# A change to a kernel

A Trainium2 kernel in raw Bass. Each change is traced through the code before it is run; then its result is given, and at the end why.

## The inputs

From the reference program:

~~~python
kernel_name = 'mk_gps_d2_gnn_r16_e6b60b'
~~~

The reference program's inputs, by name, type and shape:

~~~text
x: float32 [6250, 256]
src: int32 [100000]
dst: int32 [100000]
edge_attr_10: float32 [100000, 10]
edge_attr_4: float32 [100000, 4]
L0_gnn_W1: float32 [256, 1024]
L0_gnn_b1: float32 [1024]
L0_gnn_gamma: float32 [1024]
L0_gnn_beta: float32 [1024]
L0_gnn_W2: float32 [1024, 256]
L0_gnn_b2: float32 [256]
L0_mix_w_norm1: float32 [256]
L0_mix_w_qkv: float32 [256, 768]
L0_mix_w_out: float32 [256, 256]
L0_mix_b_out: float32 [256]
L0_mix_w_norm2: float32 [256]
L0_ffn_router_w1: float32 [256, 128]
L0_ffn_router_b1: float32 [128]
L0_ffn_router_w2: float32 [128, 6]
L0_ffn_router_b2: float32 [6]
L0_ffn_expert_w1: float32 [6, 256, 256]
L0_ffn_expert_b1: float32 [6, 256]
L0_ffn_expert_w2: float32 [6, 256, 256]
L0_ffn_expert_b2: float32 [6, 256]
L0_ffn_expert_w3: float32 [6, 256, 256]
L0_ffn_expert_b3: float32 [6, 256]
L1_gnn_w_00_0: float32 [64, 64]
L1_gnn_w_11_0: float32 [64, 64]
L1_gnn_w_01_1: float32 [64, 64]
L1_gnn_w_10_1: float32 [64, 64]
L1_gnn_fc_w1: float32 [10, 64]
L1_gnn_fc_w2: float32 [64, 1]
L1_mix_Wqkv: float32 [1536, 256]
L1_mix_Wout: float32 [256, 512]
L1_mix_bout: float32 [256]
L1_ffn_Wr: float32 [256, 8]
L1_ffn_br: float32 [8]
L1_ffn_W1: float32 [8, 256, 512]
L1_ffn_b1: float32 [8, 512]
L1_ffn_W2: float32 [8, 512, 256]
L1_ffn_b2: float32 [8, 256]
L1_ffn_gamma: float32 [256]
L1_ffn_beta: float32 [256]
~~~

## The kernel

This version passes the check below. Parts that the changes do not touch are left out, as marked.

~~~python
import math
from contextlib import ExitStack
import concourse.bass as bass
from concourse import mybir
F32 = mybir.dt.float32
I32 = mybir.dt.int32
U32 = mybir.dt.uint32
ALU = mybir.AluOpType
ACT = mybir.ActivationFunctionType
AX = mybir.AxisListType.X
ds = bass.ds
N, D, E = 6250, 256, 100000
P = 128
TN = 125
# ... lines 15 to 26 left out
HID = 1024
# ... lines 28 to 31 left out
NE1, F1 = 8, 512
# ... lines 33 to 53 left out
        self.sem, self.names, self.at = sem, names, 0
    def done(self, ins, name):
        assert self.names[self.at % len(self.names)] == name, (self.names, self.at, name)
        self.at += 1
        ins.then_inc(self.sem, 1)
    def wait(self, eng, i, name):
        value = i * len(self.names) + self.names.index(name) + 1
        if not isinstance(value, int) or value > 0:
            eng.wait_ge(self.sem, value)
# ... lines 63 to 70 left out
    def wait(self, eng, u, h):
        value = 16 * self.per * (h + 1)
        if not isinstance(value, int) or value > 0:
            eng.wait_ge(self.sems[u], value)
def pipeline(eng, n, stages, unroll=2, loop=True):
    deepest = max(lag for _, lag in stages)
    steps = n + deepest
    first = deepest + unroll
    def one(s, k=None):
# ... lines 80 to 86 left out
    if turns < 2 or not loop:
        first, turns = steps, 0
# ... lines 89 to 96 left out
def gps_kernel(nc, A, out):
    top = ExitStack()
    sem_names = iter(range(10000))
    def sem(name):
        return top.enter_context(nc.semaphore(f"{name}_{next(sem_names)}"))
# ... lines 102 to 113 left out
        def sb(self, name, shape, dt=F32):
            return self.ctx.enter_context(nc.sbuf_tensor(f"{self.name}_{name}", shape, dt))
        def sem(self, name):
            self.sems.append(nc.alloc_semaphore(name=f"{self.name}_{name}"))
            return self.sems[-1]
# ... lines 119 to 122 left out
    def sb(name, shape, dt=F32):
        return top.enter_context(nc.sbuf_tensor(name, shape, dt))
    def scratch(name, shape, dt=F32):
# ... lines 126 to 132 left out
    with top:
        ps = top.enter_context(nc.psum_tensor("ps", [P, 8, 512], F32))
# ... lines 135 to 153 left out
        gin_scale = layer0.enter_context(nc.sbuf_tensor("gin_scale", [P, HC], F32))
        gin_bias = layer0.enter_context(nc.sbuf_tensor("gin_bias", [P, HC], F32))
        hid = layer0.enter_context(nc.sbuf_tensor("gin_hid", [P, 2, HC, BN], F32))
# ... lines 157 to 160 left out
        NT, full = 2 * NB, 96
# ... lines 162 to 224 left out
        with Phase("p0") as ph:
# ... lines 226 to 254 left out
            with nc.Block() as block:
                @block.sync
                def _(e):
                    def load_x(b):
                        x_in.start_rows(e, xin[:, PIECES[b], :], spread(A["x"])[:, PIECES[b], :], b)
                    def store_xn(b):
                        e.wait_ge(s_normed, PIECES[b].stop)
                        for part in (slice(0, CUT), slice(CUT, TN)):
                            e.dma_start(spread(xn_d[0:N, :])[part, PIECES[b], :], xn[part, PIECES[b], :]).then_inc(xn_out, 16)
# ... lines 264 to 316 left out
                def _(e):
                    for b, at in enumerate(PIECES):
                        shifted.wait(e, b, "shift")
                        for k in range(at.start, at.stop):
                            e.activation(xn[:, k, :], xin[:, k, :], ACT.Identity,
                                         bias=shift[:, k:k + 1], scale=rs[:, 0, k:k + 1]).then_inc(s_normed, 1)
# ... lines 323 to 329 left out
                    def step(ins):
                        chained(e, ins, s_v, box)
# ... lines 332 to 390 left out
        with Phase("p3f") as ph:
# ... lines 392 to 402 left out
            with nc.Block() as block:
                @block.sync
                def _(e):
                    some = e.value_load(flag0[0:1, 0:1], min_val=0, max_val=E)
                    with e.If(some > 0):
                        e.wait_ge(s_lft, 3)
                        e.dma_start(left_d, lft[:, :]).then_inc(s_own, 16)
                        e.dma_start(rows[:, :, :], xn_d[0:N, :].rearrange("(t p) f -> p t f", p=TN)).then_inc(s_own, 16)
# ... lines 411 to 415 left out
                def _(e):
                    some = e.value_load(flag0[0:1, 0:1], min_val=0, max_val=E)
                    with e.If(some > 0):
                        with e.Fori(0, NTILE) as g:
                            e.tensor_copy(now[:, :], idx[:, ds(g, 1)]).then_inc(s_idx, 1)
# ... lines 421 to 435 left out
                            e.sem_inc(s_held["PE"], 1)
# ... lines 437 to 444 left out
                def _(e):
                    some = e.value_load(flag0[0:1, 0:1], min_val=0, max_val=E)
                    with e.If(some > 0):
# ... lines 448 to 453 left out
                        with e.Fori(0, NTILE) as g:
                            e.memset(start[:, :], -float(TN)).then_inc(s_chain, 1)
                            with e.Fori(0, NT) as w:
# ... lines 457 to 459 left out
                                e.tensor_scalar(off[:, :], lft[:, ds(g, 1)], start[:, 0:1], None,
                                                ALU.subtract).then_inc(s_chain, 1)
# ... lines 462 to 471 left out
        NCH, NV = -(-NTILE // P), P // UU
# ... lines 473 to 504 left out
        with Phase("g1") as ph:
            GB, HR, SR, LEAD, AR = 12, 7, 2, 10, 4
# ... lines 507 to 510 left out
            w1 = ph.sb("w1", [P, DC, HID])
# ... lines 512 to 568 left out
            s_w, s_w1, s_c, s_z, s_d, s_v, s_bn, s_ws, s_set, s_var, s_inv, s_parts, s_wz, s_wm = (
                ph.sem(n) for n in ("w", "w1", "c", "z", "d", "v", "bn", "ws", "set", "var", "inv", "parts", "wz", "wm"))
# ... lines 571 to 600 left out
            s_m, s_one, s_eps = ph.sem("m"), ph.sem("one"), ph.sem("eps")
# ... lines 602 to 620 left out
            silu = ph.steps("silu", "silu")
# ... lines 622 to 655 left out
            with nc.Block() as block:
                @block.sync
                def _(e):
# ... lines 659 to 699 left out
                    def load_rest(i):
# ... lines 701 to 711 left out
                        e.dma_start(w1[:, :, :], chunked(A["L0_gnn_W1"])).then_inc(s_w1, 16)
# ... lines 713 to 742 left out
                def _(e):
# ... lines 744 to 781 left out
                    def root(i):
# ... lines 783 to 786 left out
                        roots.done(e.activation(rr[:, i % AR:i % AR + 1], ss[:, i % AR:i % AR + 1], ACT.Sqrt,
                                                bias=eps[0:TN, 0:1], scale=1.0 / D), "root")
                    def one_plus(i):
                        inverse.wait(e, i, "inv")
                        fin.wait(e, i - 1, "gh")
                        gate.done(e.activation(gw[:, :], wn2[:, :], ACT.Identity, bias=ones[0:TN, 0:1],
                                               scale=rr[:, i % AR:i % AR + 1]), "g")
# ... lines 794 to 826 left out
                def _(e):
# ... lines 828 to 856 left out
                        def step(ins):
                            chained(e, ins, s_split, turns)
# ... lines 859 to 904 left out
                        joined.done(e.tensor_tensor(to, to, ps[:, 2, 0:DC * HEAVY].rearrange("p (c n) -> p c n", c=DC), ALU.add), "add")
# ... lines 906 to 1004 left out
                    def radial(i):
# ... lines 1006 to 1009 left out
                        silu.wait(e, i, "silu")
# ... lines 1011 to 1014 left out
                        rads.done(e.tensor_reduce(rad[:, i * UU:(i + 1) * UU], hwr[:, :, :], AX, ALU.add), "sum")
# ... lines 1016 to 1046 left out
                    def step(ins):
                        chained(e, ins, s_v, box)
# ... lines 1049 to 1057 left out
                    step(e.tensor_tensor(gin_bias[:, :], beta, hmv[:, :, 0], ALU.subtract))
                @block.tensor
                def _(e):
# ... lines 1061 to 1154 left out
                    def product(i):
                        zs.wait(e, i, "qz")
                        if i == ALONE:
                            silu.wait(e, NV - 1, "silu")
# ... lines 1159 to 1165 left out
                    def turn_weights(i):
# ... lines 1167 to 1170 left out
                        for k, m in enumerate(ORDER):
# ... lines 1172 to 1180 left out
                    def hidden_of(i):
# ... lines 1182 to 1185 left out
                        silu.wait(e, i - 1, "silu")
# ... lines 1187 to 1192 left out
                    def turn_h(i):
                        own_in.wait(e, i % SR, i // SR)
                        formed.wait(e, i - 1, "h")
                        if i == 0:
                            xcopy.wait(e, NB - 1, "T")
                            acts.wait(e, NB - 1, "rq")
                            e.wait_ge(s_w1, 16)
# ... lines 1200 to 1205 left out
                    def project_up(q):
                        def stage(i):
# ... lines 1208 to 1211 left out
                            for k in range(2):
                                f = (2 * q + k) * P
                                for c in range(DC):
                                    mm = e.matmul(ps[:, 5 + n % 2, k * BN:(k + 1) * BN], w1[:, c, f:f + P],
# ... lines 1216 to 1218 left out
                    timeline(LAST_STEP,
# ... lines 1220 to 1223 left out
                             (MIX, [(mix_out, 3), (mix_turn, 1)]), (NEAR, [(product, 13), (denominators, 8)]),
                             (FAR, [(far(product), 14), (far(denominators), 8)]),
                             *((UPQ[q], [(project_up(q), 0)]) for q in (3, 2, 1, 0)), (UPS, [(turn_h, 0)]),
# ... lines 1227 to 1244 stand in the diff
                self.st = ph.sb(f"{name}_st", [TN, bufs, tiles, 6])
                self.mv = ph.sb(f"{name}_mv", [TN, bufs, tiles, 2]) if mv is None else mv
                self.pre = ph.sb(f"{name}_pre", [TN, bufs, tiles])
# ... lines 1248 to 1268 left out
            def scaled(self, e, u, t, dst, src):
                return e.tensor_scalar(dst, src, self.mv[:, u, t, 0:1], self.rs[:, u, t:t + 1],
                                       ALU.subtract, ALU.mult)
# ... lines 1272 to 1291 left out
        gates = layer0.enter_context(nc.sbuf_tensor("gates", [TN, NT, 2], F32))
# ... lines 1293 to 1295 left out
        XB = 4
        xr = layer0.enter_context(nc.sbuf_tensor("job_in", [P, XB, 2, RW], F32))
        x_in = Landing([sem(f"job_in{u}") for u in range(XB)])
        def load_job(e, j):
            at = e.value_load(job_row[0:1, j:j + 1], min_val=0, max_val=NE0 * CAP + (NPADS - NE0 - 1) * JOB)
            return lambda: x_in.start(e.dma_start(xr[:, j % XB, :, :],
                                                  jobs_d[ds(at, JOB), :].rearrange("(t p) f -> p t f", t=2)), j % XB)
        with Phase("p5") as ph:
# ... lines 1304 to 1313 left out
            before = ph.sb("before", [TN, TN])
            token = ph.sb("token", [TN, NT])
            rank = ph.sb("rank", [TN, NE0])
            region = ph.sb("region", [P, NE0])
            upto = ph.sb("upto", [P, NE0, NE0])
            lg = ph.sb("lg", [TN, NT, NE0])
            prob = ph.sb("prob", [TN, NT, NE0])
            keys = ph.sb("keys", [TN, NT, NE0])
            big = ph.sb("big", [TN, NT])
            best = ph.sb("best", [TN, 2, NT])
            meta = ph.sb("meta", [TN, NT, 2])
            second = ph.sb("second", [TN, NT])
            picks = ph.sb("picks", [TN, 2, NT, NE0])
            chosen = ph.sb("chosen", [TN, 2, NT, NE0])
# ... lines 1328 to 1364 left out
            copied = ph.steps("copied", "cols")
# ... lines 1366 to 1379 left out
            for b, (lo, hi) in enumerate(BATCHES):
# ... lines 1381 to 1383 left out
            assert list(SEND.values()) == list(range(4 * NB))
# ... lines 1385 to 1389 left out
            def pad_rows(e, at, b):
                rows = jobs_d[ds(at, JOB), :].rearrange("(t p) f -> p t f", t=2)
                e.dma_start(rows[:, :, 0:D], blank[:, :, :]).then_inc(s_pad, 16)
                e.dma_start(rows[:, :, D:RW], pad[:, b, :, :]).then_inc(s_pad, 16)
            def pad_tails(e, experts):
                e.wait_ge(s_ending, 2)
                for x in experts:
                    at = e.value_load(tail[0:1, x:x + 1], min_val=0, max_val=NE0 * CAP - JOB)
                    e.dma_start(jobs_d[ds(at, JOB), :].rearrange("(p t) f -> p t f", t=2),
# ... lines 1399 to 1401 left out
            with nc.Block() as block:
                @block.sync
                def _(e):
# ... lines 1405 to 1411 left out
                    for i in range(NB):
# ... lines 1413 to 1420 left out
                        if i >= 2:
                            down.wait(e, i - 2, "rows")
                            h_in.start(e.dma_start(hid[:, slot(i), :, :].rearrange("p c n -> p (c n)"),
                                                   h1_d[ds(ORDER5[i], 1), :, :].rearrange("b p n -> (b p) n")), slot(i))
# ... lines 1425 to 1436 left out
                def _(e):
                    def bn_relu(half):
                        def stage(i):
                            if i >= 2:
                                h_in.wait(e, slot(i), (i - 2) // 2)
                            for c in range(HC // 2 * half, HC // 2 * (half + 1)):
                                relu.done(e.activation(hid[:, slot(i), c, :], hid[:, slot(i), c, :], ACT.Relu,
                                                       bias=gin_bias[:, c:c + 1], scale=gin_scale[:, c:c + 1]), str(c))
                        return stage
                    def copy(i):
                        turn.wait(e, i, "turn")
                        rhid.wait(e, i - 2, "rh")
                        copied.done(e.activation(f1T[:, i % 2, :, :],
                                                 ps[:, 2, 0:2 * BN].rearrange("p (c n) -> p c n", c=DC),
                                                 ACT.Copy), "cols")
                    def router_relu(i):
# ... lines 1453 to 1456 left out
                        ract.done(e.activation(rh[:, i % 2, :], ps[:, 3, 0:BN], ACT.Relu, bias=rb1[:, 0:1]), "relu")
# ... lines 1458 to 1466 left out
                    e.activation(ending.rearrange("p (a f) -> p a f", f=RW // 3),
                                 ones[:, 0:RW // 3].unsqueeze(1).broadcast_to([P, NE0 * 2 * 3, RW // 3]),
                                 ACT.Copy, scale=0.0).then_inc(s_ending, 1)
                    e.wait_ge(s_k, 3)
                    e.wait_ge(s_ending, 1)
                    e.activation(endings[:, :, :, D], pad[:, 0:NE0, :, 0], ACT.Copy).then_inc(s_ending, 1)
# ... lines 1473 to 1475 left out
                def _(e):
# ... lines 1477 to 1489 left out
                    def turned(i):
                        ln.norm.wait(e, i, "f1")
                        copied.wait(e, i - 1, "cols")
# ... lines 1493 to 1498 left out
                    def router(i):
                        if i == 0:
                            e.wait_ge(s_w, 80)
                        copied.wait(e, i, "cols")
# ... lines 1503 to 1560 left out
                def _(e):
                    box = [0]
                    def step(ins):
                        chained(e, ins, s_v, box)
# ... lines 1565 to 1611 left out
                    def pick(k, at, n, to):
                        ranks = rank[:, :].unsqueeze(1).broadcast_to([TN, n, NE0])
# ... lines 1614 to 1697 left out
        with Phase("p6") as ph:
            WB, YB, ZB, AB = 3, 4, 4, 4
            wj = ph.sb("wj", [P, WB, WW])
            flat = hid[:, :, :, :].rearrange("p u c n -> p (u c n)")
# ... lines 1702 to 1715 left out
            copied = ph.steps("copied", "x")
            up = [ph.steps(n, "mm") for n in ("a", "b", "c")]
# ... lines 1718 to 1720 left out
            first = ph.steps("first", "g1", "a")
# ... lines 1722 to 1733 left out
            with nc.Block() as block:
# ... lines 1735 to 1754 left out
                def _(e):
# ... lines 1756 to 1769 left out
                    def normed(m):
# ... lines 1771 to 1773 left out
                        for t in range(2):
                            for name, to, x in (("s", xm[:, r, t, 0:MUL], acc[:, r, t, 0:MUL]),
                                                ("v", xm[:, r, t, MUL:D].rearrange("p (m i) -> p i m", m=3),
                                                 acc[:, r, t, MUL:D].rearrange("p (i m) -> p i m", m=3))):
                                ln.norm.done(e.activation(to, x, ACT.Identity, bias=shift[:, r, t:t + 1],
                                                          scale=ln.rs[:, i, t:t + 1]), f"{name}{t}")
                    def gate_first(m):
                        z_in.wait(e, m % ZB, m // ZB)
                        gated.done(e.activation(acc[:, m % AB, 0, :], z[:, m % ZB, 0, 0, :], ACT.Copy,
                                                scale=gates[:, 2 * ORDER5[m], 0:1]), "g0")
# ... lines 1784 to 1789 left out
                def _(e):
                    def turn_x(j, u, h):
                        x_in.wait(e, j % XB, j // XB)
                        copied.wait(e, j - 1, "x")
# ... lines 1794 to 1798 left out
                    def layer(k, src):
                        def stage(j, u, h):
                            if k == 0:
                                weights.wait(e, j, "w")
                                copied.wait(e, j, "x")
                            else:
                                act[k - 1].wait(e, j, "c1")
                            act[k].wait(e, j - 2, "c1")
# ... lines 1807 to 1813 left out
                    def layer_c(j, u, h):
                        act[1].wait(e, j, "c1")
# ... lines 1816 to 1824 left out
                def _(e):
# ... lines 1826 to 1833 left out
                    def first_gate(m):
# ... lines 1835 to 1839 left out
                        first.wait(e, m, "g1")
# ... lines 1841 to 1845 left out
                def _(e):
# ... lines 1847 to 1865 left out
                    def mix(m):
                        r = m % AB
                        for t in range(2):
                            first.wait(e, m, "a")
# ... lines 1870 to 1892 left out
        def edge_sums(e, bank, rows, hotw, w=WIN, at=0):
# ... lines 1894 to 1903 left out
        def sums_of(bank, w=WIN, at=0):
            at = at + (copies(4 * w) - 1) * 4 * w
            return ps[:, bank, at:at + SL * w].rearrange("p (k n) -> p k n", k=SL)
        with Phase("p8f") as ph:
# ... lines 1908 to 1931 left out
            s_pad, s_eT, s_ec, s_hid, s_silu, s_w, s_wz = (ph.sem(n) for n in ("pad", "eT", "ec", "hid", "silu", "w", "wz"))
            with nc.Block() as block:
                @block.sync
                def _(e):
                    some = e.value_load(flag0[0:1, 0:1], min_val=0, max_val=E)
                    with e.If(some > 0):
# ... lines 1938 to 1945 left out
                        with e.Fori(0, NT) as i:
                            e.dma_start(x2, tile_of(xm_d[0:N, :], i)).then_inc(s_x2, 16)
                            e.wait_ge(s_y, 1)
                            e.sem_clear(s_y)
                            e.dma_start(tile_of(xm_d[N:2 * N, :], i), x2).then_inc(s_st, 16)
# ... lines 1951 to 1953 left out
                def _(e):
                    some = e.value_load(flag0[0:1, 0:1], min_val=0, max_val=E)
                    with e.If(some > 0):
                        e.memset(w1b[:, :, :], 0.0).then_inc(s_wz, 1)
                        e.wait_ge(s_pad, 32)
                        with e.Fori(0, NG) as g:
                            e.tensor_copy(now[:, :], idx[:, ds(g * 2, 2)]).then_inc(s_idx, 1)
                            e.wait_ge(s_idx, 1)
                            for j in range(2):
                                e.indirect_dma_start(got[:, j, :], None, xm_d[0:N, :], bass.IndirectOffsetOnAxis(
                                    ap=now[:, j:j + 1], axis=0)).then_inc(s_rows, 16)
                            e.dma_start(emb[:, :, :], emb_d[ds(g * (2 * P), 2 * P), :].rearrange("(j p) f -> p j f", p=P))\
# ... lines 1966 to 1974 left out
                def _(e):
                    some = e.value_load(flag0[0:1, 0:1], min_val=0, max_val=E)
                    with e.If(some > 0):
                        with e.Fori(0, NG) as g:
                            e.wait_ge(s_eT, 1)
                            e.activation(embT[:, :], ps[0:2 * K1, 2, 0:P], ACT.Copy).then_inc(s_ec, 1)
                            e.wait_ge(s_hid, 1)
                            e.activation(hs, ps[:, 3, 0:2 * C1].rearrange("p (j c) -> p j c", j=2), ACT.Silu,
                                         scale=K1 ** -0.5).then_inc(s_silu, 1)
# ... lines 1984 to 1986 left out
                def _(e):
                    some = e.value_load(flag0[0:1, 0:1], min_val=0, max_val=E)
# ... lines 1989 to 1992 left out
                            e.sem_inc(s_held["PE"], 1)
# ... lines 1994 to 2011 left out
                def _(e):
                    some = e.value_load(flag0[0:1, 0:1], min_val=0, max_val=E)
                    wt = wts[:, 0:NTILE, :].rearrange("p (g j) k -> p g j k", j=2)
                    with e.If(some > 0):
                        e.memset(msg[:, :, :], 0.0).then_inc(s_l, 1)
                        e.wait_ge(s_l, 16 * 4 + 1)
                        with e.Fori(0, NG) as g:
# ... lines 2019 to 2021 left out
                            e.tensor_reduce(rad[:, :], hwr, AX, ALU.add).then_inc(s_w, 1)
# ... lines 2023 to 2025 left out
                            e.tensor_tensor(wr[:, :, :], wt[:, ds(g, 1), :, :].rearrange("p g j k -> p (g j) k"),
# ... lines 2027 to 2029 left out
                            with e.Fori(0, NW) as w:
# ... lines 2031 to 2033 left out
                                e.tensor_scalar(off[:, :], left[:, ds(g, 1), :].rearrange("p g j -> p (g j)"),
                                                start[:, 0:1], None, ALU.subtract).then_inc(s_chain, 1)
# ... lines 2036 to 2041 left out
                                to = msg[:, :, ds(w * WIN, WIN)]
# ... lines 2043 to 2047 left out
                        with e.Fori(0, NT) as i:
                            e.tensor_copy(mt[:, :, :], msg[:, :, ds(i * TN, TN)]).then_inc(s_mt, 1)
                            e.wait_ge(s_x2, i * 16 + 16)
                            e.wait_ge(s_mm, i + 1)
                            e.tensor_copy(off[0:TN, 0:1], xm_root[:, ds(i, 1)]).then_inc(s_half, 1)
# ... lines 2053 to 2057 left out
        rwt = sb("rwt", [P, DC, NE1])
        br = sb("br", [1, NE1])
        s_head = sem("head")
        with Phase("g2") as ph:
            GB, HR, LEAD, FIRST = 13, 7, 5, 0
            XI, XB, XR, FR = 5, 4, 8, 4
# ... lines 2064 to 2100 left out
            f3 = ph.sb("f3", [TN, FR, D])
            f3T = ph.sb("f3T", [P, FR, DC, TN])
# ... lines 2103 to 2111 left out
            silu = ph.steps("silu", "silu")
# ... lines 2113 to 2124 left out
            sizes = ph.steps("sizes", "sum", "mean", "prod")
# ... lines 2126 to 2132 left out
            f_out, t_out = (Landing([sem(f"{n}{u}") for u in range(FR)]) for n in ("fo", "to"))
# ... lines 2134 to 2139 left out
            copied = ph.steps("copied", "c0", "c1")
            GROUPS = every(FIRST, 1, NG)
            UNITS = [(n, v) for n in range(1, NCH) for v in range(NV)]
            RAD = [FIRST + 4 + P // 2 * (n - 1) + 13 * v // 4 for n, v in UNITS]
            CHUNKS = [RAD[NV * n + NV - 1] for n in range(NCH - 1)]
# ... lines 2145 to 2151 left out
            ZERO = [b if b < RB else P9[b - RB] + 5 for b in range(NT)]
            for b in range(RB, NT):
                assert ZERO[b] < FIRST + OPENS[b - 1] // 2 + LEAD + 2, b
            assert sorted(ZERO) == ZERO
            PAIRS = [P9[b] for b in range(1, NT, 2)]
            F3 = [P9[b | 1] + 12 + 3 * (b % 2) for b in range(NT)]
            LAST_STEP = P9[-1] + 26
            XT, KB, V, DOTS = 4, 3, 5, 6
            ROWS, TURN, FREE = 3, 5, (0, 1, 4, 6)
            ALONE = -(-(MIX[0] + 10 - FIRST) // 4) * 4
            assert WINS[ALONE - 1] <= 36
            ADDS = [GROUPS[g] + LEAD + (2 if g >= ALONE else 3 - g % 2) for g in range(NG)]
            def last_of(g):
                return g if g >= ALONE else g | 1
            def bank_of(g):
                return (FREE[g % 4], 0) if g >= ALONE else (g // 2 % 2, g % 2 * D)
            BEFORE = [max((last_of(k) for k in range(g) if bank_of(k)[0] == bank_of(g)[0] and last_of(k) < g), default=-1)
# ... lines 2169 to 2171 left out
            with nc.Block() as block:
                @block.sync
                def _(e):
# ... lines 2175 to 2192 left out
                    off = e.value_load(own_row[0:1, 0:1], min_val=0, max_val=N)
                    def load_rest(i):
                        e.dma_start(wq[:, :, :], chunked(A["L1_mix_Wq"])).then_inc(s_c, 16)
                        e.dma_start(wo[:, :, :], chunked(A["L1_mix_WoutT"])).then_inc(s_c, 16)
                        e.dma_start(f3[:, 0, :], A["L1_mix_bout"].partition_broadcast(TN)).then_inc(s_c, 16)
                        e.dma_start(rwt[:, :, :], chunked(A["L1_ffn_Wr"])).then_inc(s_head, 16)
                        e.dma_start(br[:, :], A["L1_ffn_br"].rearrange("(a n) -> a n", a=1)).then_inc(s_head, 16)
                    def load(i):
# ... lines 2201 to 2209 left out
                        x_in.start(e.dma_start(x2[:, i % XI, :], xm_d[ds(off + i * TN, TN), :]), i % XI)
# ... lines 2211 to 2213 left out
                    def store_f3(i):
                        ln.norm.wait(e, i, "f")
                        f_out.start(e.dma_start(tile_of(f3_d, i), f3[:, i % FR, :]), i % FR)
                    def store_f3T(i):
                        copied.wait(e, i, "c1")
                        t_out.start(e.dma_start(f3T_d[i], f3T[:, i % FR, :, :].rearrange("p c n -> p (c n)")), i % FR)
                    timeline(LAST_STEP, (CHUNKS[:-1], [(lambda i: load_emb(i + 2), 2)]), (KV, [(store_kT, 4), (load_kv, 0)]), ([FIRST], [(load_rest, 0)]),
                             (P9, [(load, 0), (store_x3, 6)]), (F3, [(store_f3, 1), (store_f3T, 6)]))
                @block.gpsimd
                def _(e):
                    def gather(g):
                        summed.wait(e, g - GB, "sums")
                        e.sem_inc(s_held["Pool"], 1)
                        for j in range(2):
                            landed.start(e.indirect_dma_start(
                                got[:, 2 * (g % GB) + j, :], None, xm_d[0:N, :],
# ... lines 2230 to 2232 left out
                def _(e):
                    def zero(b):
# ... lines 2235 to 2237 left out
                        for part in (*pads, to):
                            ins = e.activation(part, iota[:, 0:1].unsqueeze(2).broadcast_to([P, SL, part.shape[2]]), ACT.Copy)
                        blank.done(ins, "zero")
                    def square(i):
                        sizes.wait(e, i - 1, "sum")
                        dots.wait(e, i - 2, "dots")
                        for q, bank, to, name, copy in ((0, KB, k1, "k", "raw"), (H1, V, v1, "v", "copy")):
# ... lines 2245 to 2247 left out
                            squares.done(e.activation(to[:, i % 2, :], ps[0:TN, bank, :], ACT.Copy), copy)
# ... lines 2249 to 2252 left out
                    def deviations(i):
                        ln.stats.wait(e, 2 * i + 1, "pre")
                        ln.norm.wait(e, 2 * i + 1 - XR, "f")
                        at = slice(2 * i % XR, 2 * i % XR + 2)
                        spread_of.done(e.activation(ln.rs[:, at, 0], ln.pre[:, at, 0], ACT.Sqrt), "dev")
                    def copy(i):
# ... lines 2259 to 2265 stand in the diff
                        ready.wait(e, g, "hot")
                        scaled.wait(e, n - 1, "wr")
                        summed.wait(e, g - HR, "sums")
                        w = WINS[g]
                        for m in range(4):
                            ins = e.activation(hotw[:, u, 1, m * w:(m + 1) * w], hot[:, u, 1, 0:w], ACT.Copy,
                                               scale=chunk(n)[:, k, m:m + 1])
                        ready1.done(ins, "hotw")
                    def copy_emb(i):
                        eturn.wait(e, i, "turn")
                        hidden.wait(e, i - 2, "hid")
                        ecopy.done(e.activation(embT[:, i % 2, :], ps[0:UU * K1, 2, 0:P], ACT.Copy), "embT")
                    def do_silu(i):
                        hidden.wait(e, i, "hid")
                        rads.wait(e, i - 2, "mul")
                        silu.done(e.activation(hs[:, i % 2, :, :],
                                               ps[:, 7, 0:UU * C1].rearrange("p (u c) -> p u c", u=UU),
                                               ACT.Silu, scale=K1 ** -0.5), "silu")
                    timeline(LAST_STEP, (GROUPS, [(weigh, 3)]), (RAD, [(do_silu, 7), (copy_emb, 3)]), (ZERO, [(zero, 0)]),
                             (KV, [(square, 7), (roots, 10)]), (PAIRS, [(deviations, 9)]), (F3, [(copy, 4)]))
                @block.vector
                def _(e):
                    e.memset(w1b[:, :, :], 0.0).then_inc(s_wz, 1)
                    def mask(i):
                        e.memset(same[:, :], 0.0).then_inc(s_z, 1)
                        e.wait_ge(s_z, 1)
                        for q in range(2):
                            qs = slice(q * HD1, (q + 1) * HD1)
                            e.memset(same[qs, qs], 1.0 / N).then_inc(s_z, 1)
                    def centre(i):
                        e.wait_ge(s_w, 16)
                        heads = wkv[:, :, :].rearrange("p c (h d) -> p (c h) d", d=HD1)
                        e.tensor_reduce(means[:, :], heads, AX, ALU.add).then_inc(s_p, 1)
# ... lines 2299 to 2312 left out
                    def radial(i):
# ... lines 2314 to 2317 left out
                        silu.wait(e, i, "silu")
# ... lines 2319 to 2322 left out
                        n, v = UNITS[i]
                        if v == 0:
                            rturn.wait(e, n - 2, "T")
                        rads.done(e.tensor_reduce(rad[:, v * UU:(v + 1) * UU], hwr[:, :, :], AX, ALU.add), "sum")
# ... lines 2327 to 2333 left out
                    places = [e.alloc_register(f"g2_place{k}") for k in range(4)]
                    def accumulate(g):
                        if g % 4 == 0:
                            k = min(4, NG - g)
                            e.reg_load(places[0:k], base[0:1, g:g + k])
                        at = e.snap(places[g % 4], min_val=0, max_val=RING1 - 1)
# ... lines 2340 to 2345 left out
                        to = ring[:, :, ds(at, w)]
                        added.done(e.tensor_tensor(to, to, sums_of(bank_of(g)[0], w, bank_of(g)[1]), ALU.add), "add")
# ... lines 2348 to 2357 left out
                    def size(i):
# ... lines 2359 to 2361 left out
                        sizes.done(e.tensor_reduce(ms[:, u, :], sq[:, :, :], AX, ALU.add), "sum")
                        sizes.wait(e, i, "sum")
                        sizes.done(e.tensor_scalar(ms[:, u, :], ms[:, u, :], 1.0 / HD1, 1e-5, ALU.mult, ALU.add), "mean")
                        sizes.wait(e, i, "mean")
# ... lines 2366 to 2390 left out
                    def add_bias(i):
                        if i == 0:
                            e.wait_ge(s_c, 48)
                            e.tensor_copy(bout[:, 0:MUL], f3[:, 0, 0:MUL]).then_inc(s_b, 1)
                            e.tensor_copy(by_part(bout[:, MUL:D]), by_vector(f3[:, 0, MUL:D])).then_inc(s_b, 1)
# ... lines 2396 to 2412 left out
                    def f3_of(i):
                        if i % 2 == 0:
                            at = slice(i % XR, i % XR + 2)
# ... lines 2416 to 2418 left out
                        turn.wait(e, i - FR, "turn")
                        f_out.wait(e, i % FR, i // FR - 1)
                        ln.norm.done(ln.scaled(e, i % XR, 0, f3[:, i % FR, :], x3[:, i % XR, :]), "f")
                    timeline(LAST_STEP, (ADDS[0::2], [(lambda i: accumulate(2 * i), 0)]), (ADDS[1::2], [(lambda i: accumulate(2 * i + 1), 0)]), ([P9[b] for b in FOLD], [(fold, 3)]),
                             (RAD, [(radial, 9)]), (CHUNKS, [(scale_weights, 12)]), (GROUPS, [(make_hot, 1)]), ([FIRST], [(centre, 1)]), ([FIRST + 8], [(mask, 0)]),
                             (KV, [(scale_k, 11), (size, 8), (copy_k, 3)]),
                             (MIX, [(mix_masked, 0), (mix_inner, 2), (mix_outer, 4)]),
                             (F3, [(f3_of, 0)]), (P9, [(x3_of, 5), (add_bias, 3)]))
                @block.tensor
                def _(e):
# ... lines 2429 to 2435 left out
                    def turn_emb(i):
                        n, v = UNITS[i]
# ... lines 2438 to 2446 left out
                    def hidden_of(i):
# ... lines 2448 to 2450 left out
                        silu.wait(e, i - 1, "silu")
# ... lines 2452 to 2469 left out
                    def products(i):
                        kn.wait(e, i, "k")
                        squares.wait(e, i, "copy")
                        for j in range(IC):
                            js = slice(j * P, (j + 1) * P)
# ... lines 2475 to 2491 left out
                    def product(i):
# ... lines 2493 to 2501 left out
                            folded.wait(e, FOLD.index(i), "pad")
                        for k in range(SL):
                            mm = e.matmul(to[:, FILLED[k]], ring[:, k, cols(i)], wm[:, k, FILLED[k]], start=False, stop=(k == SL - 1))
# ... lines 2505 to 2513 stand in the diff
                             (KV, [(products, 13), (project, 5), (turn_k, 2)]), (MIX, [(mix_wo, 1), (mix_wq, 3)]), (F3, [(turned, 3)]),
                             (P9, [(product, 4)]))
        with Phase("p11") as ph:
            FC = F1 // P
            w1 = ph.sb("w1", [P, 2, DC, F1])
            w2 = ph.sb("w2", [P, 2, FC, D])
            b1 = ph.sb("b1", [P, 2, FC])
            bias = ph.sb("bias", [TN, D])
            gamma = ph.sb("gamma", [TN, D])
            beta = ph.sb("beta", [TN, D])
            gates = ph.sb("gates", [P, 2])
            b2 = ph.sb("b2", [1, 2, D])
# ... lines 2526 to 2538 stand in the diff
            gate = flat[0:1, at + 3 * NE1 + 6:at + 3 * NE1 + 8]
            chosen = ph.sb("chosen", [1, 2], I32)
            f3T = ph.sb("f3T", [P, 2, 2, DC * TN])
            hid = ph.sb("hid", [P, 2, 2, FC, BN])
            f3 = ph.sb("f3", [TN, 2, 2, D])
# ... lines 2544 to 2551 left out
            sums = ph.steps("sums", "bias", "z")
            ln = RowNorm(ph, "ln", ("n0", "n1"))
            fin = ph.steps("fin", "beta", "gamma", "out")
            with nc.Block() as block:
                @block.sync
                def _(e):
                    for landing, n in ((x_out, XR), (f_out, FR), (t_out, FR)):
                        for u in range(n):
                            landing.wait(e, u, (NT - 1 - u) // n)
                    def load_columns(i, u, h):
                        up.wait(e, i - 2, BANKS[-1])
                        c_in.start(e.dma_start(f3T[:, u, :, :], f3T_d[ds(i * 2, 2), :, :].rearrange("t p n -> p t n")), u)
                    def load_rows(i, u, h):
                        sums.wait(e, i - 2, "bias")
                        f_in.start(e.dma_start(f3[:, u, :, :], rows_of(f3_d, i)), u)
                        fin.wait(e, i - 2, "beta")
                        x_in.start(e.dma_start(x3[:, u, :, :], rows_of(x3_d, i)), u)
                    def store(i, u, h):
                        fin.wait(e, i, "out")
                        y_out.start(e.dma_start(rows_of(out, i), y[:, u, :, :]), u)
# ... lines 2572 to 2581 stand in the diff
                    load_columns(1, 1, 0)
                    for k in range(2):
                        e.dma_start(w2[:, k, :, :], A["L1_ffn_W2"][ds(x[k], 1), :, :]
                                    .rearrange("e (c p) n -> p (e c) n", p=P)).then_inc(s_w2, 16)
                        e.dma_start(b2[:, k, :], A["L1_ffn_b2"][ds(x[k], 1), :]).then_inc(s_w2, 16)
# ... lines 2587 to 2589 left out
                    def later(load):
                        return lambda i, u, h: None if isinstance(i, int) and i < 2 else load(i, u, h)
# ... lines 2592 to 2595 left out
                def _(e):
                    e.wait_ge(s_head, 2 * 16)
                    e.wait_ge(s_pe, 1)
                    for c in range(DC):
                        mm = e.matmul(ps[0:1, 6, 0:NE1], mean[:, c:c + 1], rwt[:, c, :],
# ... lines 2601 to 2603 left out
                    e.matmul(ps[:, 7, 0:2], ones[0:1, :], gate[:, :], start=True, stop=True).then_inc(s_pe, 1)
                    def layer_up(i, u, h):
                        c_in.wait(e, u, h)
                        for q in range(FC):
# ... lines 2608 to 2615 stand in the diff
                                                  start=(c == 0), stop=(c == DC - 1))
                            up.done(mm, BANKS[q])
                    def layer_down(i, u, h):
                        if isinstance(i, int) and i == 0:
# ... lines 2620 to 2631 left out
                                              w2[:, k, f, :], start=(j == 0), stop=(j == 2 * FC - 1))
                        down.done(mm, "rows")
                    pipeline(e, NB, [(layer_down, 1), (layer_up, 0)])
                @block.scalar
# ... lines 2636 to 2642 stand in the diff
                        if isinstance(i, int) and i == 0:
                            e.wait_ge(s_b1, 2 * 16)
                        down.wait(e, i - 2, "rows")
                        for q in range(FC):
                            up.wait(e, i, BANKS[q])
                            for m in range(2):
                                k, f = divmod(2 * q + m, FC)
                                ins = e.activation(hid[:, u, k, f, :], ps[:, q, m * BN:(m + 1) * BN], ACT.Gelu,
                                                   bias=b1[:, k, f:f + 1])
# ... lines 2652 to 2656 left out
                @block.vector
                def _(e):
                    box = [0]
# ... lines 2660 to 2687 stand in the diff
                    e.sem_inc(s_e, 1)
                    e.wait_ge(s_e, 6)
                    step(e.tensor_scalar(one[:, :], gate[:, 1:2], 1.0, None, ALU.add))
                    step(e.reciprocal(gate[:, 0:1], one[:, :]))
# ... lines 2692 to 2703 left out
                    step(e.tensor_copy(bias[:, :], ps[0:TN, 6, 0:D]))
# ... lines 2705 to 2707 left out
                    def residual(i, u, h):
# ... lines 2709 to 2713 left out
                        sums.done(e.tensor_tensor(z[:, u, :, :], f3[:, u, :, :], both(bias), ALU.add), "bias")
                        down.wait(e, i, "rows")
                        sums.wait(e, i, "bias")
# ... lines 2717 to 2730 left out
def lay_out(inputs):
# ... lines 2732 to 2734 left out
    inner = wqkv.shape[0] // 3
# ... lines 2736 to 2739 left out
def kernel(**inputs):
# ... lines 2741 to 2745 left out
    for name, a in lay_out(inputs).items():
        a = _np.ascontiguousarray(a)
        arrays[f"in_{name}"] = a
        args[name] = nc.dram_tensor(f"in_{name}", a.shape, mybir.dt.from_np(a.dtype), kind="ExternalInput").ap()
    out = nc.dram_tensor("out_0", (N, D), F32, kind="ExternalOutput").ap()
# ... lines 2751 to 2753 left out
~~~

## The check

Each version is built for the chip and then run in the instruction-level simulator with its race detector on. The run must end, and the outputs must be finite and agree with the reference within bounds. A version can fail by a data race, a semaphore race, a deadlock, NaN or inf, wrong values, a read of memory that it has not written, or a refusal by the build. The simulator fills memory that was never written with NaN and refuses most reads of bytes that still belong to an earlier tile.

## Change 1, to the kernel above

~~~diff
--- before.py
+++ after.py
@@ -1227,18 +1227,6 @@
                              (WTS, [(turn_weights, 2)]), (EDGE, [(hidden_of, 5), (turn_emb, 1)]),
                              ([EDGE[-1]], [(turn_radial, 11)]))
         tables.close()
-        def pick_two(e, step, prob, rank, best, first, keys, picks):
-            shape = list(prob.shape)
-            ranks = rank.unsqueeze(1).broadcast_to(shape)
-            for k in range(2):
-                step(e.tensor_reduce(best[:, k, :], prob, AX, ALU.max))
-                step(e.tensor_tensor(keys, prob, best[:, k, :].unsqueeze(2).broadcast_to(shape), ALU.is_equal))
-                step(e.tensor_tensor(keys, keys, ranks, ALU.mult))
-                step(e.tensor_reduce(first[:, k, :], keys, AX, ALU.max))
-                step(e.tensor_tensor(picks[:, k, :, :], ranks, first[:, k, :].unsqueeze(2).broadcast_to(shape),
-                                     ALU.is_equal))
-                if k == 0:
-                    step(e.scalar_tensor_tensor(prob, picks[:, k, :, :], -2.0, prob, ALU.mult, ALU.add))
         class RowNorm:
             def __init__(self, ph, name, writes, tiles=2, bufs=2, mv=None, rs=None):
                 self.tiles, self.bufs = tiles, bufs
@@ -2259,7 +2247,7 @@
                         turn.wait(e, i, "turn")
                         t_out.wait(e, i % FR, i // FR - 1)
                         for c in range(DC):
-                            copied.done(e.activation(f3T[:, i % FR, c, :], ps[:, TURN, c * TN:(c + 1) * TN], ACT.Copy,
+                            copied.done(e.activation(f3T[:, i % FR, c, :], ps[:, TURN, i % 2 * D + c * TN:i % 2 * D + (c + 1) * TN], ACT.Copy,
                                                      accum_out=fsum[:, c, i:i + 1]), f"c{c}")
                     def weigh(g):
                         u, n, k = g % HR, g // (P // 2), 2 * g % P + 1
@@ -2505,9 +2493,10 @@
                         rows.done(mm, "rows")
                     def turned(i):
                         ln.norm.wait(e, i, "f")
-                        copied.wait(e, i - 1, "c1")
+                        copied.wait(e, i - 2, "c1")
                         for c in range(DC):
-                            mm = e.transpose(ps[:, TURN, c * TN:(c + 1) * TN], f3[:, i % FR, c * P:(c + 1) * P],
+                            at = i % 2 * D + c * TN
+                            mm = e.transpose(ps[:, TURN, at:at + TN], f3[:, i % FR, c * P:(c + 1) * P],
                                              ident[0:TN, 0:TN])
                         turn.done(mm, "turn")
                     timeline(LAST_STEP, (GROUPS, [(sums, LEAD)]), (RAD, [(hidden_of, 5), (turn_emb, 1)]), (CHUNKS, [(turn_radial, 11)]),
@@ -2526,13 +2515,13 @@
             CAPACITY = -(-N * 5 // (4 * NE1))
             s_in, s_b1, s_w2, s_sc, s_v, s_e, s_pe, s_sel = (
                 ph.sem(n) for n in ("in", "b1", "w2", "sc", "v", "e", "pe", "sel"))
-            s_w1 = [ph.sem(f"w1_{k}") for k in range(2)]
+            s_w1 = [ph.sem(f"w1_{k}") for k in range(3)]
+            W1_PARTS = [(0, slice(0, F1 // 2)), (0, slice(F1 // 2, F1)), (1, slice(0, F1))]
             flat = wts[:, :, :].rearrange("p r k -> p (r k)")
             mean = flat[:, 0:DC]
             lg, ex, rw, rank = (flat[0:1, DC + k * NE1:DC + (k + 1) * NE1] for k in range(4))
             at = DC + 4 * NE1
-            keys = flat[0:1, at:at + NE1].rearrange("p (a n) -> p a n", a=1)
-            picks = flat[0:1, at + NE1:at + 3 * NE1].rearrange("p (k a n) -> p k a n", k=2, a=1)
+            keys, rest = (flat[0:1, at + k * NE1:at + (k + 1) * NE1] for k in range(2))
             best = flat[0:1, at + 3 * NE1:at + 3 * NE1 + 2].rearrange("p (k a) -> p k a", k=2)
             first = flat[0:1, at + 3 * NE1 + 2:at + 3 * NE1 + 4].rearrange("p (k a) -> p k a", k=2)
             one = flat[0:1, at + 3 * NE1 + 4:at + 3 * NE1 + 5]
@@ -2572,10 +2561,12 @@
                     load_columns(0, 0, 0)
                     load_rows(0, 0, 0)
                     e.wait_ge(s_sel, 1)
-                    x = [e.value_load(chosen[0:1, k:k + 1], min_val=0, max_val=NE1 - 1) for k in range(2)]
-                    for k in range(2):
-                        e.dma_start(w1[:, k, :, :], A["L1_ffn_W1"][ds(x[k], 1), :, :]
-                                    .rearrange("e (c p) n -> p (e c) n", p=P)).then_inc(s_w1[k], 16)
+                    picked = [e.alloc_register(f"p11_expert{k}") for k in range(2)]
+                    e.reg_load(picked, chosen[0:1, 0:2])
+                    x = [e.snap(r, min_val=0, max_val=NE1 - 1) for r in picked]
+                    for done, (k, at) in zip(s_w1, W1_PARTS):
+                        e.dma_start(w1[:, k, :, at], A["L1_ffn_W1"][ds(x[k], 1), :, at]
+                                    .rearrange("e (c p) n -> p (e c) n", p=P)).then_inc(done, 16)
                     for k in range(2):
                         e.dma_start(b1[:, k, :], A["L1_ffn_b1"][ds(x[k], 1), :].rearrange("e (c p) -> p (e c)", p=P),
                                     allow_slow_non_contiguous=True).then_inc(s_b1, 16)
@@ -2608,8 +2599,9 @@
                             act.wait(e, i - 1, BANKS[q])
                             for m in range(2):
                                 k, f = divmod(2 * q + m, FC)
-                                if isinstance(i, int) and i == 0 and f == 0:
-                                    e.wait_ge(s_w1[k], 16)
+                                for done, (x, at) in zip(s_w1, W1_PARTS):
+                                    if isinstance(i, int) and i == 0 and (k, f * P) == (x, at.start):
+                                        e.wait_ge(done, 16)
                                 for c in range(DC):
                                     mm = e.matmul(ps[:, q, m * BN:(m + 1) * BN], w1[:, k, c, f * P:(f + 1) * P],
                                                   f3T[:, u, :, c * TN:(c + 1) * TN],
@@ -2636,7 +2628,7 @@
                 def _(e):
                     for k in range(2):
                         e.wait_ge(s_e, 2 * k + 1)
-                        e.activation(ex[:, :], lg[:, :], ACT.Exp).then_inc(s_e, 1)
+                        e.activation(ex[:, :], lg[:, :], ACT.Exp, scale=-1.0, bias=one[:, 0:1]).then_inc(s_e, 1)
                     e.wait_ge(s_e, 5)
                     e.activation(gate[:, 1:2], one[:, :], ACT.Exp).then_inc(s_e, 1)
                     def gelu(i, u, h):
@@ -2660,28 +2652,30 @@
                     def step(ins):
                         chained(e, ins, s_v, box)
                     def softmax(k):
-                        step(e.tensor_reduce(one[:, :], lg[:, :], AX, ALU.max))
-                        step(e.tensor_scalar(lg[:, :], lg[:, :], one[:, 0:1], None, ALU.subtract))
+                        step(e.tensor_reduce(one[:, :], lg[:, :], AX, ALU.min))
                         e.sem_inc(s_e, 1)
                         e.wait_ge(s_e, 2 * k + 2)
                         step(e.tensor_reduce(one[:, :], ex[:, :], AX, ALU.add))
                         step(e.reciprocal(one[:, :], one[:, :]))
                         step(e.tensor_scalar(rw[:, :], ex[:, :], one[:, 0:1], None, ALU.mult))
                     step(e.tensor_reduce(mean[:, :], fsum[:, :, :], AX, ALU.add))
-                    step(e.tensor_scalar(mean[:, :], mean[:, :], 1.0 / N, None, ALU.mult))
                     e.sem_inc(s_pe, 1)
                     step(e.tensor_scalar(rank[:, :], iota[0:1, 0:NE1], -1.0, 8.0, ALU.mult, ALU.add))
                     e.wait_ge(s_head, 2 * 16)
                     e.wait_ge(s_pe, 2)
-                    step(e.tensor_tensor(lg[:, :], ps[0:1, 6, 0:NE1], br[:, :], ALU.add))
+                    step(e.scalar_tensor_tensor(lg[:, :], ps[0:1, 6, 0:NE1], -1.0 / N, br[:, :], ALU.mult, ALU.subtract))
                     softmax(0)
                     step(e.tensor_scalar(lg[:, :], rw[:, :], float(N), None, ALU.mult))
                     step(e.reciprocal(lg[:, :], lg[:, :]))
                     step(e.tensor_scalar(lg[:, :], lg[:, :], float(CAPACITY), 1.0, ALU.mult, ALU.min))
-                    step(e.tensor_tensor(lg[:, :], lg[:, :], rw[:, :], ALU.mult))
+                    step(e.scalar_tensor_tensor(lg[:, :], lg[:, :], -1.0, rw[:, :], ALU.mult, ALU.mult))
                     softmax(1)
-                    pick_two(e, step, rw[:, :].unsqueeze(1), rank[:, :], best[:, :, :], first[:, :, :],
-                             keys[:, :, :], picks[:, :, :, :])
+                    for k, x in enumerate((rw, rest)):
+                        step(e.tensor_reduce(best[:, k, :], x[:, :], AX, ALU.max))
+                        step(e.scalar_tensor_tensor(keys[:, :], x[:, :], best[:, k, 0:1], rank[:, :], ALU.is_equal, ALU.mult))
+                        step(e.tensor_reduce(first[:, k, :], keys[:, :], AX, ALU.max))
+                        if k == 0:
+                            step(e.scalar_tensor_tensor(rest[:, :], rank[:, :], first[:, 0, 0:1], rw[:, :], ALU.not_equal, ALU.mult))
                     step(e.tensor_scalar(chosen[:, :], first[:, :, 0], -1.0, 8.0, ALU.mult, ALU.add))
                     e.sem_inc(s_sel, 1)
                     step(e.tensor_tensor(one[:, :], best[:, 1, :], best[:, 0, :], ALU.subtract))
~~~

### Trace

1. Hunks in order.
 - `pick_two` is deleted; `RowNorm` stays.
 - g2 scalar `copy`: the source becomes `ps[:, TURN, i % 2 * D + c * TN : ...]`, bank 5.
 - g2 tensor `turned`: the wait goes from `copied` of i-1 to i-2; the output moves to column `i % 2 * D + c * TN` of bank 5.
 - p11 setup: `s_w1` gets three semaphores; `W1_PARTS` is new; `keys` becomes 2-D; `rest` replaces `picks`.
 - p11 sync: one `reg_load` of two registers with `snap`; three W1 DMAs.
 - p11 tensor: waits per W1 part.
 - p11 scalar: Exp takes `scale=-1.0, bias=one`.
 - p11 vector: negated softmax, inlined top-two selection, and 1/N folded into the logits.

2. Does anything still call `pick_two`? The printed call in p11 is replaced. p5 defines its own `pick(k, at, n, to)`. No other printed line names it.

3. Column arithmetic in g2: D = 256, TN = 125. Even i uses 0:125 and 125:250. Odd i uses 256:381 and 381:506. The last end is 506, below 512, so one bank holds both. `copy` and `turned` form identical offsets, so each reads what the other wrote.

4. Are the bytes protected with `copied.wait(e, i - 2, "c1")`? For i = 0 and 1 the value is not positive and no wait is issued, but these are the first transposes into the two halves. For i = 2, columns 0:250 were read by `copy(0)`, and `c1` of 0 is awaited. The last tile, 49, waits for 47. At byte level this closes, and the transposes accumulate onto nothing.

5. Is the bank protected? Before, `turned(i)` waited for `copy(i-1)` to finish, so PE and ACT never met in bank 5 here. Now `turned(1)` writes columns 256:506 while `copy(0)` may read 0:250, in all four quadrants. The Trainium skill's PSUM page says that any two engines in one bank and quadrant at once collide, disjoint columns included, and that colliding readers mostly get wrong data. An order must come from another chain.

6. First candidate: the DVE chain. `turned(i)` waits for `ln.norm` "f" of i. Printed `f3_of(i)` waits for `turn` of i-FR, with FR = 4, and for `f_out`; its waits at 2416 to 2418 are left out. For an odd tile of a pair, F3 is P9+15 and `f3_of` stands in that step. `copy` of the even tile stands at P9+12+4 = P9+16, after it in the schedule. `deviations` for the pair is at P9+9, ahead of `copy(even)` on ACT, so the statistics chain gives no order either.

7. Second candidate: the group sums on PE. `turned(odd)` stands at P9+18. In that step PE runs the sums of the group started at P9+13, whose `weigh` stands at P9+16 on ACT. `copy(even)` is also at P9+16, but the ACT timeline lists `weigh` first and `copy` last. A completed `weigh` therefore does not show a completed `copy`; the body of `timeline` is left out. Near the end this chain goes away as well: GROUPS has one entry per step and stops, while the last F3 steps follow the last P9. There PE has only products and transposes.

8. Can they meet in time? With no groups left, DVE makes f3(48) and then f3(49), 256 columns each. PE transposes 48 and ACT starts two activations of 125 columns with accumulator outputs. By the ScalarE page's figures each takes roughly 186 + 0.833 · 125 = 290 ns before the accumulator read. DVE needs about (256 + 58)/0.96 = 327 ns or more for the next tile. Then PE writes bank 5 while ACT may be on its second read. The overlap is plausible, and no printed semaphore excludes it.

9. Does the surrounding code treat half banks as independent? `bank_of(g)` puts groups g and g|1 in halves of one bank. ADDS puts both adds at one step: for even g it is g+LEAD+3 and for the odd partner (g+1)+LEAD+2, both g+8, after the partner's sums at g+6. `last_of` and `BEFORE` likewise reckon by the pair. That arrangement keeps DVE reads away from PE writes of the same bank. The new `turned` does not follow it.

10. W1 parts: (0, 0:256), (0, 256:512), (1, 0:512). The loop visits (k,f) = (0,0), (0,1), (0,2), (0,3), (1,0) and so on. The tests `(k, f * P) == (x, at.start)` fire at (0,0), (0,2) and (1,0), each before the first read of its part. Each semaphore gets one DMA of 16. Source and destination both have [P, 2, width]. This closes.

11. Registers: `e.reg_load(picked, chosen[0:1, 0:2])` has the form of `places[0:k]` in g2, and `snap` bounds both to 0..7. `chosen` is written before `s_sel`. Closed.

12. Softmax: `lg = ps * (-1/N) - br` is the negated logit, with the unscaled mean sum accounted for. `one = min(lg)` is minus the largest logit, and Exp(-lg + one) is exp(logit - max). The ACT reads of `one` and `lg` follow s_e = 2k+1. DVE overwrites `one` only after s_e = 2k+2. The second input is -min(CAP/(N·rw), 1)·rw, negated as needed. The arguments are at most zero, so no overflow arises.

13. Selection: `keys = (rw == best) * rank`, and its maximum is the lowest index on a tie. `rest = (rank != first) * rw` is written at k = 0 before its read at k = 1, and it zeroes only the chosen expert. `rest` spans at+8 to at+16, clear of `best` at at+24. `best[:, k, 0:1]` and `first[:, 0, 0:1]` are [1,1] scalars. Ranks 8..1 map back to 0..7. Closed.

14. Weighing: the p11 changes hold. The g2 change keeps its bytes apart but removes the only printed order between ACT's read and PE's next write in PSUM bank 5. The forecast is a bank conflict in g2, before p11 is reached. The remaining doubt is an unseen wait in the omitted lines.

Verdict before the run: it fails with a data race (chance of passing: 42 in 100).

### Result

The version failed with a data race.

~~~text
PsumBankConflict: PSUM bank conflict (core 0): PE WRITE(ps) and the earlier Activation READ(ps) both use PSUM bank 5, partitions 0-31, and nothing orders them: the earlier instruction is Activation instruction #2720 and engine PE is only synchronized with Activation instructions through #2718.
Prior Instruction I-34806 : ACT Activation out=[dt.float32@g2_f3T_set+125:[[1000, 128], [1, 125]], dt.float32@fsum_set+50:[[100, 128], [1, 1]]] in=[dt.float32@ps_set+2685:[[4096, 128], [1, 125]], 0, 1, 0] func=ActivationFunctionType.Copy  update:S[g2_copied]++1
Current Instruction I-47462 :  PE Matmult wait:S[g2_ln_norm]>=2 out=[dt.float32@ps_set+2816:[[4096, 128], [1, 125]]] in=[dt.float32@ident_set:[[128, 125], [1, 125]], dt.float32@g2_f3_set+256:[[1024, 125], [1, 128]]] start_tensor_calc=True stop_tensor_calc=True is_transpose=True tile_size=(128, 128) tile_position=(0, 0) 
~~~

## Trying a fix

Step 5 found it: `ps` offset 2685 is `copy(0)`, c = 1, in bank 5; 2816 is `turned(1)`, c = 0, at column 256. PE waits only for `ln_norm` 2, covering ACT through #2718, not #2720. Waiting for `copied` of i-1 restores bank order.

~~~diff
--- before.py
+++ after.py
@@ -2494,5 +2494,5 @@
                     def turned(i):
                         ln.norm.wait(e, i, "f")
-                        copied.wait(e, i - 2, "c1")
+                        copied.wait(e, i - 1, "c1")
                         for c in range(DC):
                             at = i % 2 * D + c * TN
~~~

`turned(i)` now starts after both reads by `copy(i - 1)`, as in the passing kernel, while the alternating halves stay. `copy(0)` itself waits for `turned(0)`, and the passing kernel had the same wait in the same schedule, so the wait closes no cycle. No column or semaphore count changes. The remaining risk is in p11, which the failed run never reached: the negated softmax, the inlined selection and the W1 parts. Steps 10 to 13 find these sound, so a pass is likely. Chance of passing: 90 in 100.

The patched version passed the check.

The run confirms that the i-1 wait removes the conflict and that p11 passes; the patched version was not run on a chip. The patch cures the fault and gives up the overlap of `turned(i)` with `copy(i - 1)`, so the halves stay without their use. One reading goes too far: "covering ACT through #2718". The message gives #2718 as PE's synchronized point and does not tie it to the `ln_norm` wait.

## Why change 1 failed

The rule that decides is on the Trainium skill's PSUM page: two engines may not be in one bank and quadrant at once, even at disjoint columns. Before the change, the wait for `copied` of i-1 kept each tile's transposes behind the previous tile's reads. On a chip an actual overlap raises `PSUM_COLLISION` and can corrupt the read (not run).

The trace in hindsight. The forecast was right, and by the real cause. Steps 4 and 5 decided it: no wait for i = 1, with disjoint columns in one bank and the same quadrants. One figure in step 8 is false: by the Vector page an fp32 `tensor_scalar` within SBUF can run at 2×, and then the formula used gives (128 + 58)/0.96, about 194 ns, not 327, which makes the overlap more plausible, not less. Step 8 worked its timing on tiles 48 and 49, whereas the message names tiles 0 and 1, so the conflict did not need the end of the groups. The result settles the doubt of steps 6, 7 and 14: no unseen wait orders the first odd tile behind `copy(0)`. Steps 6 and 7 rested partly on left-out lines of `f3_of` and `timeline`. Step 9 is stated too widely: the halves and the shared add step hold only for groups below `ALONE`, and from there `bank_of` gives column 0 of bank `FREE[g % 4]` and ADDS is `GROUPS[g] + LEAD + 2`. The patched version leaves the p11 hunks unchanged and passes, which agrees with steps 10 to 13 as far as the simulator goes.

To carry over. When a double buffer in PSUM is made from two halves of one bank and the wait is relaxed by one turn, check order between engines by bank and quadrant, not by column; keep the wait of one turn or another order of the read before the next write, or give the second buffer its own bank and check which other engines read or write that bank.
